# A change to a kernel

A Trainium2 kernel in raw Bass. Each change is traced through the code before it is run; then its result is given, and at the end why.

## The inputs

From the reference program:

~~~python
kernel_name = 'mk_flamingo_gated_d1_seqx_r8_a2ba96'
~~~

The reference program's inputs, by name, type and shape:

~~~text
x: float32 [4, 256, 256]
ctx_1024: float32 [4, 256, 128]
fside_BxSx2_0: float32 [4, 256, 2]
g_xattn: float32 [1]
g_ffn: float32 [1]
L0_xattn_Wq: float32 [256, 256]
L0_xattn_Wkv: float32 [128, 512]
L0_xattn_Wout: float32 [256, 256]
L0_xattn_bout: float32 [256]
L0_ffn_sw1: float32 [2, 256, 176]
L0_ffn_sb1: float32 [2, 176]
L0_ffn_sw2: float32 [2, 176, 256]
L0_ffn_sb2: float32 [2, 256]
L0_ffn_rw1: float32 [32, 256, 176]
L0_ffn_rb1: float32 [32, 176]
L0_ffn_rw2: float32 [32, 176, 256]
L0_ffn_rb2: float32 [32, 256]
L0_ffn_router_w: float32 [256, 32]
L0_ffn_router_b: float32 [32]
~~~

## The kernel

This version passes the check below. Parts that the changes do not touch are left out, as marked.

~~~python
from contextlib import ExitStack
import numpy as np
import concourse.bass as bass
from concourse import mybir
ALU = mybir.AluOpType
ACT = mybir.ActivationFunctionType
AX = mybir.AxisListType
F32 = mybir.dt.float32
F32R = mybir.dt.float32r
BF16 = mybir.dt.bfloat16
P = 128
WARM_UP, WARM_START, WARM_FILL = 7, 11, 6
BANK = 512
def gated_cross_attention_moe(
    nc, x, ctx, pos, g_xattn, g_ffn, wq, wkv, wout, bout,
    sw1, sb1, sw2, sb2, rw1, rb1, rw2, rb2, router_w, router_b, out,
):
    B, N, D = x.shape
    C = ctx.shape[2]
    HD = 8
    H = D // HD
    NT = B * N // P
    TB = N // P
    KD = D // P
    GH = 4
    HR = P // GH
    NG = H // GH
    GROUPS = B * NG
    PAIRS = GROUPS // 2
    SLOT = HR // 2
    TOK = B * N
    HALF = TOK // 2
    SCALE = float(1.0 / np.sqrt(np.float32(HD)))
    EPS = 1e-5
    NS, _, HID = sw1.shape
    NE = rw1.shape[0]
    TOPK = 6
    UNUSED, TAKEN = float(np.float32(-3.0e38)), float(np.float32(3.0e38))
    RT = NE * HID // P
    assert RT * P == NE * HID and HALF == BANK and C == P and NS * HID % P + NE == P
    SFULL, SREST = divmod(NS * HID, P)
    SHT = SFULL + 1
    TILES = SHT + RT
    RING, AHEAD = 5, 2
    SB_ROW = RT
    R_MAX = 3 * HD
    with ExitStack() as keep:
        def sb(name, shape, dt=F32, where=keep):
            return where.enter_context(nc.sbuf_tensor(name, shape, dt))
        def sem(name):
            return keep.enter_context(nc.semaphore(name))
# ... lines 52 to 54 left out
        ident = sb("ident", [P, P])
# ... lines 56 to 74 left out
        attn = sb("attn", [P, NT, D])
# ... lines 76 to 78 left out
        def sa(name, shape, dt=F32):
            return sb(name, shape, dt, early)
# ... lines 81 to 96 left out
        QK = [sa(f"QK{i}", [P, 2, N], F32R) for i in range(RING)]
        QT = [sa(f"QT{i}", [P, N], F32R) for i in range(2)]
        nmax = [sa(f"nmax{i}", [P, TB, GH]) for i in range(2)]
        probs = [sa(f"probs{i}", [P, TB, GH, N]) for i in range(2)]
        oT = [sa(f"oT{i}", [P, N]) for i in range(2)]
        rden = [sa(f"rden{i}", [P, TB, 2, GH]) for i in range(2)]
        Vpairs = Vx[:, :, :, :].rearrange("p n (m s h) r -> p n m s h r", s=2, h=GH)
        attnT = [Vx[:, n].rearrange("p h r -> p (h r)")[:, 0:TB * D].rearrange("p (t k q) -> p t k q", t=TB, k=KD)
                 for n in (0, 3)]
        xn2 = Vx[:, 4:6].rearrange("p a h r -> p (a h r)").rearrange("p (b t d) -> p b t d", b=B, t=TB)
# ... lines 107 to 113 left out
        G = [sb(f"G{i}", [P, TOK]) for i in range(3)]
# ... lines 115 to 130 left out
        gd = nc.dram_tensor("gates_by_expert", [NE, TOK], F32, kind="Internal").ap()
        yT = xT32
        res = attn
        psum = keep.enter_context(nc.psum_tensor("psum", [P, 8, BANK], F32))
        banks = [psum[:, i, :] for i in range(8)]
# ... lines 136 to 152 left out
        t_mm, t_ok, s_mm, s_max, mhi_ok, m_ok, t2_mm, q2_ok, st_mm, exp_ok, pv_mm, o_ok, ot_mm, rd_ok, norm_ok = (
            sem(n) for n in ("t_mm", "t_ok", "s_mm", "s_max", "mhi_ok", "m_ok", "t2_mm", "q2_ok",
                             "st_mm", "exp_ok", "pv_mm", "o_ok", "ot_mm", "rd_ok", "norm_ok"))
        aT_mm, aT_ok, pj_mm, xn2_ok, x2T_mm, x2T_ok, rt_mm, lg_ok, pj_ok, xb_ok = (
            sem(n) for n in ("aT_mm", "aT_ok", "pj_mm", "xn2_ok", "x2T_mm", "x2T_ok", "rt_mm", "lg_ok", "pj_ok", "xb_ok"))
        b1_mm, b1_ok, sub_ok, pexp_ok, gates_ok, gT_mm, gd_st = (
            sem(n) for n in ("b1_mm", "b1_ok", "sub_ok", "pexp_ok", "gates_ok", "gT_mm", "gd_st"))
        gTf_ok = [sem(f"gTf_ok{half}") for half in range(2)]
        g_ld = [sem(f"g_ld{i}") for i in range(len(G))]
        half_ok, ws_hi, ws_ok, h_mm, relu_ok, hh_ok, hl_ok, y_mm, act_sync, pool_sync = (
            sem(n) for n in ("half_ok", "ws_hi", "ws_ok", "h_mm", "relu_ok", "hh_ok", "hl_ok", "y_mm", "act_sync", "pool_sync"))
        hl2_ok, blank_ok = sem("hl2_ok"), sem("blank_ok")
        hu_ok, rhh_ok, rhl_ok = (sem(n) for n in ("hu_ok", "rhh_ok", "rhl_ok"))
        y_done, yb_mm, res_ok, stored = (sem(n) for n in ("y_done", "yb_mm", "res_ok", "stored"))
        xh_ok = [sem(f"xh_ok{half}") for half in range(2)]
        xl_ok = [sem(f"xl_ok{half}") for half in range(2)]
        yT_ok = [sem(f"yT_ok{half}") for half in range(2)]
        A_CT, A_XT, A_Q, A_B1 = banks[0:2], banks[6:8], banks[0:2], banks[7]
        A_KV = [psum[:, 2:4, :], psum[:, 4:6, :]]
        S_BANK, ST_BANK, O_BANK, T_BANK, T2_BANK = banks[0:3], banks[3:5], banks[5], banks[6], banks[7]
        C_AT = [T_BANK] * (B - 1) + [T2_BANK]
        C_PJ = [[T_BANK, T_BANK] for b in range(B - 1)] + [[T2_BANK, T_BANK]]
        C_XT, C_RTT, C_RT = [banks[2], banks[3], banks[4], T_BANK], banks[1], banks[2]
        Y_BANK = banks[0:4]
        H_BANK, GT_BANK = banks[4:8], banks[6:8]
        E_BANK = banks[4:8]
        ATTN_STEPS = [NG * (b + 1) + 5 for b in range(B - 1)]
        PROJ_STEPS = {NG * (b + 1) + 7 + 2 * t: (b, t) for b in range(B - 1) for t in range(TB)}
        SB, STB = len(S_BANK), len(ST_BANK)
        OUT_BANK = [T2_BANK[:, N:2 * N]] * PAIRS
        OUT_BANK[PAIRS - 2] = S_BANK[1][:, 0:N]
        LAST_ST = {GROUPS - 2: [ST_BANK[0], ST_BANK[1], S_BANK[0], S_BANK[1]],
                   GROUPS - 1: [S_BANK[2], ST_BANK[0], ST_BANK[1], S_BANK[0]]}
        def st_bank(g, n):
            return LAST_ST[g][n] if g in LAST_ST else ST_BANK[n % STB]
        xf = x.rearrange("b (t p) d -> p (b t) d", p=P)
        of = out.rearrange("b (t p) d -> p (b t) d", p=P)
        def rows_to_partitions(v, n):
            return v.partition_broadcast(n)
        block = keep.enter_context(nc.Block())
        @block.sync
        def _(sp):
            cf = ctx.rearrange("b (t p) c -> p (b t) c", p=P)
            def load_rows(b):
                sp.dma_start(x_sb[:, TB * b:TB * b + TB, :], xf[:, TB * b:TB * b + TB, :]).then_inc(x_ld[b], 16)
            def load_context(b):
                sp.dma_start(ctx_sb[:, TB * b:TB * b + TB, :], cf[:, TB * b:TB * b + TB, :]).then_inc(ctx_ld[b], 16)
# ... lines 200 to 229 left out
            sp.dma_start(w2s[SREST:P, SFULL, :], rb2).then_inc(ws_ld, 16)
            sp.wait_ge(norm_ok, PAIRS)
            w1v = rw1.rearrange("e (k p) h -> p k e h", p=P)
            w1d = w1[:, :, :].rearrange("p k (e h) -> p k e h", h=HID)
            w2v = rw2.rearrange("e h n -> (e h) n").rearrange("(t p) n -> p t n", p=P)
            def load_first(c, k):
                e0, e1 = c * NE // 2, (c + 1) * NE // 2
                sp.dma_start(w1d[:, k, e0:e1, :], w1v[:, k, e0:e1, :]).then_inc(w_ld[c], 16)
            def load_second(c, k):
                t0, t1 = (c * KD + k) * RT // (2 * KD), (c * KD + k + 1) * RT // (2 * KD)
                sp.dma_start(w2[:, t0:t1, :], w2v[:, t0:t1, :]).then_inc(w_ld[c], 16)
            def load_weights(c):
                for k in range(KD):
                    load_first(c, k)
                for k in range(KD):
                    load_second(c, k)
# ... lines 246 to 272 left out
        def _(pool):
            steps = [0]
            def then(ins):
                steps[0] += 1
                ins.then_inc(pool_step, 1)
                pool.wait_ge(pool_step, steps[0])
# ... lines 279 to 287 left out
            def inverse_root(n, tiles):
                pool.wait_ge(var_ok, n)
                pool.tensor_tensor(rough[:, tiles], veps[:, tiles], halves[:, tiles], ALU.pow).then_inc(root_ok, 1)
# ... lines 291 to 299 left out
            for b in range(B):
                pool.wait_ge(hi_ok, 2 * b + 1)
                rows = slice(TB * b, TB * b + TB)
                q32, k32 = (qk32[b % 2][:, n].rearrange("p t (h d) -> p t h d", d=HD) for n in range(2))
                pool.tensor_tensor(Kx[:, rows, :, 2 * HD:3 * HD], k32, Kx[:, rows, :, 0:HD], ALU.subtract).then_inc(lo_ok, 1)
                pool.wait_ge(hi_ok, 2 * b + 2)
                pool.tensor_tensor(Qx[:, rows, :, HD:2 * HD], q32, Qx[:, rows, :, 0:HD], ALU.subtract).then_inc(lo_ok, 1)
            def residual_with_bias(n):
                if n == 0:
                    pool.wait_ge(act_step, 2)
                    pool.wait_ge(out_w_ld, 64)
                    then(pool.tensor_scalar(bout_sb[:, :], bout_sb[:, :], gx[:, 0:1], None, ALU.mult))
                    pool.wait_ge(xn_ok, NT)
                pool.tensor_tensor(x_sb[:, n, :], x_sb[:, n, :], bout_sb[:, :], ALU.add).then_inc(xb_ok, 1)
            def maxima(g):
                b, n = g // NG, g % NG
                dst = Qx[:, TB * b:TB * b + TB, GH * n:GH * n + GH, :]
                pool.wait_ge(s_max, 4 * g + 4)
                pool.tensor_copy(dst[:, :, :, R_MAX], nmax[g % 2][:, :, :]).then_inc(mhi_ok, 1)
                pool.wait_ge(mhi_ok, g + 1)
                pool.tensor_tensor(dst[:, :, :, R_MAX + 1], nmax[g % 2][:, :, :], dst[:, :, :, R_MAX],
                                   ALU.subtract).then_inc(m_ok, 1)
            def shared_high(t):
                if t == 0:
                    pool.wait_ge(ws_ld, 16 * (KD + 3))
                rows = P if t < SFULL else SREST
                pool.tensor_copy(w1h[t][:, :, 0:rows], w1s[:, :, P * t:P * t + rows]).then_inc(ws_hi, 1)
                pool.tensor_copy(w2h[t][:, :], w2s[:, t, :]).then_inc(ws_hi, 1)
            def shared_low_first(t):
                rows = P if t < SFULL else SREST
                pool.wait_ge(ws_hi, 2 * t + 1)
                pool.tensor_tensor(w1l[t][:, :, 0:rows], w1s[:, :, P * t:P * t + rows], w1h[t][:, :, 0:rows],
                                   ALU.subtract).then_inc(ws_ok, 1)
            def shared_low_second(t):
                pool.wait_ge(ws_hi, 2 * t + 2)
                pool.tensor_tensor(w2l[t][:, :], w2s[:, t, :], w2h[t][:, :], ALU.subtract).then_inc(ws_ok, 1)
# ... lines 336 to 346 left out
            def shared_low_part(u):
                t, half = u // 2, u % 2
                rows = P if t < SFULL else SREST
                cols = slice(half * HALF, (half + 1) * HALF)
                pool.wait_ge(hh_ok, u + 1)
                pool.tensor_tensor(hl[t % 2][0:rows, cols], hr[half][0:rows, :], hh[t % 2][0:rows, cols],
                                   ALU.subtract).then_inc(hl_ok, 1)
            inverse_root(4, slice(0, 2 * TB))
            pool.wait_ge(norm_ok, PAIRS)
            pool.memset(gates[:, :, 0:SREST], 0.0).then_inc(blank_ok, 1)
            inverse_root(5, slice(2 * TB, 3 * TB))
            inverse_root(6, slice(3 * TB, NT))
            pool.wait_ge(xn2_ok, NT)
            for b in (0, 2, 3):
                cols = slice(TB * b * P, TB * (b + 1) * P)
                pool.wait_ge(xh_ok[b // (B // 2)], b % (B // 2) + 1)
                pool.tensor_tensor(xTl[:, :, cols], xT32[:, :, cols], xTh[:, :, cols], ALU.subtract).then_inc(xl_ok[b // (B // 2)], 1)
# ... lines 364 to 387 left out
        def _(act):
            act.dma_start(pos_sb[:, :, :], pos.rearrange("b (t p) a -> p (b t) a", p=P)).then_inc(pos_ld, 16)
            def context(b):
                act.wait_ge(cT_mm, b + 1)
                act.activation(ctxT[:, TB * b:TB * b + TB, :],
                               A_CT[b % 2][:, (b // 2) * TB * P:(b // 2 + 1) * TB * P].rearrange("p (t q) -> p t q", q=P),
                               ACT.Copy).then_inc(cT_ok, 1)
            def normalise_rows(b, dst, done):
                for t in range(TB):
                    n = TB * b + t
                    act.activation(dst[:, t, :], x_sb[:, n, :], ACT.Identity, bias=shift[:, n:n + 1],
                                   scale=rstd[:, n:n + 1]).then_inc(done, 1)
            def evacuate(b):
                act.wait_ge(xT_mm, b + 1)
                act.activation(xnT[:, b], A_XT[b % 2].rearrange("p (t k q) -> p t k q", t=TB, k=KD), ACT.Copy).then_inc(xT_ok, 1)
            context(0)
            context(1)
            act.wait_ge(ang_ok, 1)
            act.activation(trig[:, :, :, :], ang[:, :, :].rearrange("p s (t f) -> p s t f", f=4), ACT.Sin).then_inc(trig_ok, 1)
            def read_values(b):
                act.wait_ge(kv_mm, TB * (b + 1))
                for second in range(2):
                    act.activation(Vpairs[:, TB * b:TB * b + TB, :, second, :, SLOT * second:SLOT * second + HD],
                                   A_KV[b % 2][:, :, D:2 * D].rearrange("p t (m s h d) -> p t m s h d", s=2, h=GH, d=HD)[:, :, :, second],
                                   ACT.Copy).then_inc(v_ok, 1)
            def evacuate_t(i):
                act.wait_ge(t_mm, i + 1)
                act.activation(QK[i % RING][:, :, :], T_BANK[:, :].rearrange("p (a n) -> p a n", a=2), ACT.Copy).then_inc(t_ok, 1)
            def high_parts(b):
                rows = slice(TB * b, TB * b + TB)
                q32, k32 = (qk32[b % 2][:, n].rearrange("p t (h d) -> p t h d", d=HD) for n in range(2))
                act.wait_ge(rot_ok, 2 * b + 1)
                act.activation(Kx[:, rows, :, 0:HD], k32, ACT.Copy).then_inc(hi_ok, 1)
                act.activation(Kx[:, rows, :, HD:2 * HD], k32, ACT.Copy)
                act.wait_ge(rot_ok, 2 * b + 2)
                act.activation(Qx[:, rows, :, 0:HD], q32, ACT.Copy).then_inc(hi_ok, 1)
                act.activation(Qx[:, rows, :, 2 * HD:3 * HD], q32, ACT.Copy).then_inc(qkv_read, 1)
# ... lines 425 to 449 left out
            def exponentials(g, n):
                act.wait_ge(st_mm, 4 * g + n + 1)
                if n == 0 and g >= 2:
                    act.wait_ge(pv_mm, g - 1)
                act.activation(probs[g % 2][:, :, n, :],
                               st_bank(g, n)[:, :].rearrange("p (t q) -> p t q", t=TB),
                               ACT.Exp, scale=SCALE).then_inc(exp_ok, 1)
            def queries_with_max(g):
                act.wait_ge(t2_mm, g + 1)
                act.activation(QT[g % 2][:, :], T2_BANK[:, 0:N], ACT.Copy).then_inc(q2_ok, 1)
            def outputs_copied(p):
                act.wait_ge(pv_mm, 2 * p + 2)
                act.activation(oT[p % 2][:, :], O_BANK[:, 0:N], ACT.Copy).then_inc(o_ok, 1)
            def step(i):
                g, late = i - 2, i - 3
                if i - 1 in ATTN_STEPS:
                    transposed_attention(ATTN_STEPS.index(i - 1))
                if 0 <= late:
                    exponentials(late, 2)
                    exponentials(late, 3)
                if i >= 5 and i % 2:
                    outputs_copied((i - 5) // 2)
                if i + AHEAD < GROUPS:
                    evacuate_t(i + AHEAD)
                if 0 <= g:
                    exponentials(g, 0)
                    exponentials(g, 1)
                if i >= 1:
                    queries_with_max(i - 1)
            def transposed_attention(b):
                act.wait_ge(aT_mm, b + 1)
                if b >= 2:
                    act.wait_ge(pj_mm, TB * (b - 1))
                act.activation(attnT[b % 2], C_AT[b].rearrange("p (t k q) -> p t k q", t=TB, k=KD), ACT.Copy).then_inc(aT_ok, 1)
            for i in range(GROUPS):
                step(i)
            exponentials(GROUPS - 3, 2)
            exponentials(GROUPS - 3, 3)
            queries_with_max(GROUPS - 1)
            exponentials(GROUPS - 2, 0)
            exponentials(GROUPS - 2, 1)
            outputs_copied(PAIRS - 2)
            exponentials(GROUPS - 2, 2)
            exponentials(GROUPS - 2, 3)
            for n in range(4):
                exponentials(GROUPS - 1, n)
            outputs_copied(PAIRS - 1)
            act.wait_ge(norm_ok, PAIRS)
            transposed_attention(B - 1)
            act.wait_ge(b1_ok, 2)
            def shared_relu(u):
                t, half = u // 2, u % 2
                rows = P if t < SFULL else SREST
                act.wait_ge(h_mm, u + 1)
                if t == 1:
                    act.wait_ge(hl_ok, u - 1)
                if t == 2:
                    act.wait_ge(hl2_ok, u - 3)
                act.activation(hr[half][0:rows, :], H_BANK[half][0:rows, :], ACT.Relu,
                               bias=b1half[0:rows, t:t + 1], scale=1.0 / NS).then_inc(relu_ok, 1)
            def shared_high_part(u):
                t, half = u // 2, u % 2
                if t >= 2:
                    act.wait_ge(y_mm, t - 1)
                act.wait_ge(relu_ok, u + 1)
                if t == SFULL:
                    act.wait_ge(gTf_ok[half], 1)
                act.activation(hh[t % 2][:, half * HALF:(half + 1) * HALF], hr[half][:, :],
                               ACT.Copy).then_inc(hh_ok, 1)
            def second_rows(b):
                act.wait_ge(x2T_mm, b + 1)
                cols = slice(TB * b * P, TB * (b + 1) * P)
                act.activation(xT32[:, :, cols].rearrange("p k (t q) -> p k t q", t=TB),
                               C_XT[b].rearrange("p (t k q) -> p k t q", t=TB, k=KD), ACT.Copy).then_inc(x2T_ok, 1)
            def second_rows_high(b):
                cols = slice(TB * b * P, TB * (b + 1) * P)
                act.wait_ge(x2T_ok, b + 1)
                act.activation(xTh[:, :, cols], xT32[:, :, cols], ACT.Copy).then_inc(xh_ok[b // (B // 2)], 1)
            for b in range(B - 1):
                second_rows(b)
            second_rows_high(0)
            second_rows_high(1)
            second_rows_high(2)
            second_rows(B - 1)
            second_rows_high(B - 1)
            act.wait_ge(lgT_mm, B)
            act.activation(lgT[:, :], C_RTT[:, 0:N], ACT.Copy).then_inc(lgT_ok, 1)
            shared_relu(0)
            shared_high_part(0)
# ... lines 539 to 546 left out
            act.wait_ge(hl2_ok, 1)
            act.activation(hr[0][SREST:P, :], GT_BANK[0][SREST:P, :], ACT.Copy).then_inc(gTf_ok[0], 1)
            for u in range(4, 6):
                shared_relu(u)
# ... lines 551 to 564 left out
        def _(dve):
            steps = [0]
            def then(ins):
                steps[0] += 1
                ins.then_inc(dve_step, 1)
                dve.wait_ge(dve_step, steps[0])
            TWO_PI = 2 * np.pi
            C1 = float(np.float32(6.28125))
            C2 = float(np.float32(TWO_PI - 6.28125))
            ROUND = float(1.5 * 2 ** 23)
            PI_BELOW = float(np.nextafter(np.float32(np.pi), np.float32(0)))
# ... lines 576 to 603 left out
            def statistics(first, n):
                for t in range(first, first + n):
                    ins = dve.bn_stats(stats[:, t, :], x_sb[:, t, :])
                return ins
            roots = [0]
            def variances(first, n):
                rows = slice(first, first + n)
                for t in range(first, first + n):
                    ins = dve.bn_aggr(mv[:, t, :], stats[:, t, :])
                then(ins)
                dve.tensor_tensor(veps[:, rows], mv[:, rows, 1], consts[:, 3, NT:NT + n], ALU.add).then_inc(var_ok, 1)
            def inverse_deviations(first, n):
                rows = slice(first, first + n)
                roots[0] += 1
                dve.wait_ge(root_ok, roots[0])
                then(dve.tensor_tensor(newton[:, rows], rough[:, rows], rough[:, rows], ALU.mult))
                then(dve.tensor_tensor(newton[:, rows], newton[:, rows], veps[:, rows], ALU.mult))
                then(dve.scalar_tensor_tensor(out=newton[:, rows], in0=newton[:, rows], scalar=-0.5,
                                              in1=consts[:, 3, 0:n], op0=ALU.mult, op1=ALU.add))
                then(dve.tensor_tensor(rstd[:, rows], rough[:, rows], newton[:, rows], ALU.mult))
            def row_variances(first, n):
                for t in range(first, first + n, TB):
                    dve.wait_ge(x_ld[t // TB], 16)
                    ins = statistics(t, TB)
                then(ins)
                variances(first, n)
            def row_scales(first, n):
                rows = slice(first, first + n)
                inverse_deviations(first, n)
                dve.scalar_tensor_tensor(out=shift[:, rows], in0=mv[:, rows, 0], scalar=-1.0, in1=rstd[:, rows],
                                         op0=ALU.mult, op1=ALU.mult).then_inc(rstd_ok, 1)
            def normalise_rows(b, dst, done):
                for t in range(TB):
                    n = TB * b + t
                    dve.tensor_scalar(dst[:, t, :], x_sb[:, n, :], mv[:, n, 0:1], rstd[:, n:n + 1],
                                      ALU.subtract, ALU.mult).then_inc(done, 1)
            def multiply_turns(b, n, psum):
                rows = slice(TB * b, TB * b + TB)
                c8, s8 = (v[:, rows].rearrange("p t f c -> p t (f c)").unsqueeze(2).to_broadcast([P, TB, H, 8])
                          for v in (cos8, sin8))
                src = psum.rearrange("p t (h d) -> p t h d", d=HD)
                if b >= 2:
                    dve.wait_ge(rot_ok, 2 * (b - 1))
                for part, factor in enumerate((c8, s8)):
                    ins = dve.tensor_tensor(turned[b % 2][:, n, part].rearrange("p t (h d) -> p t h d", d=HD),
                                            src, factor, ALU.mult)
                ins.then_inc(turn_mul, 1)
            def add_turns(b, n):
                pairs = [v.rearrange("p t (m c) -> p (t m) c", c=2)
                         for v in (turned[b % 2][:, n, 0], turned[b % 2][:, n, 1], qk32[b % 2][:, n])]
                dve.wait_ge(turn_mul, 2 * b + 2 - n)
                if b >= 2:
                    dve.wait_ge(qkv_read, b - 1)
                    dve.wait_ge(lo_ok, 2 * (b - 1))
                dve.tensor_tensor(pairs[2][:, :, 0], pairs[0][:, :, 0], pairs[1][:, :, 1], ALU.add)
                dve.tensor_tensor(pairs[2][:, :, 1], pairs[0][:, :, 1], pairs[1][:, :, 0], ALU.add).then_inc(rot_ok, 1)
# ... lines 660 to 669 left out
            for b in range(B):
# ... lines 671 to 682 left out
                if b == B - 1:
                    dve.wait_ge(b1_mm, 1)
                    dve.tensor_copy(b1cols[:, :], A_B1[:, 0:TILES + KD]).then_inc(b1_ok, 1)
                    dve.tensor_scalar(b1half[:, :], A_B1[:, SB_ROW:TILES], 1.0 / NS, None, ALU.mult).then_inc(b1_ok, 1)
            def row_max(i, n):
                if n == 0 and i >= 2:
                    dve.wait_ge(m_ok, i - 1)
                dve.wait_ge(s_mm, 4 * i + n + 1)
                dve.tensor_reduce(nmax[i % 2][:, :, n],
                                  S_BANK[(4 * i + n) % SB][:, :].rearrange("p (t k) -> p t k", t=TB),
                                  AX.X, ALU.max, negate=True).then_inc(s_max, 1)
            def normalise(p):
                b, g = p // (NG // 2), p % (NG // 2)
                o = OUT_BANK[p].rearrange("p (t h s c) -> p t s h c", t=TB, s=2, c=SLOT)
                if p >= 2:
                    dve.wait_ge(norm_ok, p - 1)
                dve.wait_ge(ot_mm, p + 1)
                dve.wait_ge(q2_ok, min(2 * p + 6, GROUPS))
                dve.reciprocal(rden[p % 2][:, :, :, :], o[:, :, :, :, HD]).then_inc(rd_ok, 1)
                dve.wait_ge(rd_ok, p + 1)
                for second in range(2):
                    first = GH * HD * (2 * g + second)
                    dst = attn[:, TB * b:TB * b + TB, first:first + GH * HD].rearrange("p t (h d) -> p t h d", d=HD)
                    ins = dve.tensor_tensor(dst, o[:, :, second, :, 0:HD],
                                            rden[p % 2][:, :, second].unsqueeze(3).to_broadcast([P, TB, GH, HD]), ALU.mult)
                ins.then_inc(norm_ok, 1)
            def residual(b, t):
                n = TB * b + t
                if n == 0:
                    dve.wait_ge(act_step, 2)
                    dve.wait_ge(xb_ok, NT)
                dve.wait_ge(pj_mm, n + 1)
                dve.scalar_tensor_tensor(out=x_sb[:, n, :], in0=C_PJ[b][t][:, t * D:(t + 1) * D],
                                         scalar=gx[:, 0:1], in1=x_sb[:, n, :],
                                         op0=ALU.mult, op1=ALU.add).then_inc(pj_ok, 1)
            def row_statistics(b, t):
                dve.wait_ge(pj_ok, TB * b + t + 1)
                then(statistics(TB * b + t, 1))
            for i in range(GROUPS + 2):
# ... lines 722 to 728 left out
                    row_max(i, 2)
                    row_max(i, 3)
                if i - 1 in PROJ_STEPS:
                    row_statistics(*PROJ_STEPS[i - 1])
                if i == GROUPS:
                    variances(0, 2 * TB)
            inverse_deviations(0, 2 * TB)
            for b in range(2):
                normalise_rows(b, xn2[:, b], xn2_ok)
            normalise(PAIRS - 2)
            normalise(PAIRS - 1)
            residual(B - 2, TB - 1)
            row_statistics(B - 2, TB - 1)
            variances(2 * TB, TB)
            for t in range(TB):
                residual(B - 1, t)
                row_statistics(B - 1, t)
            variances(3 * TB, TB)
            for b in range(B - 2, B):
                inverse_deviations(TB * b, TB)
                normalise_rows(b, xn2[:, b], xn2_ok)
            cols = slice(TB * P, 2 * TB * P)
            dve.wait_ge(xh_ok[0], 2)
            dve.tensor_tensor(xTl[:, :, cols], xT32[:, :, cols], xTh[:, :, cols], ALU.subtract).then_inc(xl_ok[0], 1)
            dve.memset(lg[:, :, NE:], UNUSED)
            dve.wait_ge(rt_mm, 1)
            for t in range(TB):
                dve.tensor_tensor(lg[:, :, 0:NE].rearrange("p (b t) e -> p b t e", t=TB)[:, :, t],
                                  C_RT[:, t * P:(t + 1) * P].rearrange("p (b e) -> p b e", b=B),
                                  rtb_sb[:, :].unsqueeze(1).to_broadcast([P, B, NE]), ALU.add).then_inc(lg_ok, 1)
            def per_expert(v):
                return v.unsqueeze(2).to_broadcast([P, NT, NE])
# ... lines 761 to 773 left out
            then(dve.reciprocal(red[:, 1], red[:, 0]))
            dve.tensor_tensor(gates[:, :, SREST:P], sel[:, :, :], per_expert(red[:, 1]), ALU.mult).then_inc(gates_ok, 1)
            def shared_low_part(u):
                t, half = u // 2, u % 2
                cols = slice(half * HALF, (half + 1) * HALF)
                dve.wait_ge(hh_ok, u + 1)
                dve.tensor_tensor(hl[t % 2][:, cols], hr[half][:, :], hh[t % 2][:, cols],
                                  ALU.subtract).then_inc(hl2_ok, 1)
# ... lines 782 to 788 left out
            with dve.Fori(0, RT // len(G)) as it:
                for j in range(len(G)):
                    k = (SHT + j) % 2
                    for half in range(2):
# ... lines 793 to 796 left out
                        dve.scalar_tensor_tensor(out=hu[2 * (j % 2) + half][:, :], in0=H_BANK[2 * (j % 2) + half],
                                                 scalar=b1cols[:, bass.ds(it * len(G) + j, 1)], in1=G[j][:, cols],
                                                 op0=ALU.add, op1=ALU.mult).then_inc(hu_ok, 1)
                    for half in range(2):
                        cols = slice(half * HALF, (half + 1) * HALF)
# ... lines 802 to 804 left out
            def second_half_rows(half):
                dve.wait_ge(y_done, half + 1)
                dve.tensor_scalar(yT[:, 1, half * HALF:(half + 1) * HALF], Y_BANK[2 + half][:, :],
                                  b1cols[:, TILES + 1:TILES + 2], None, ALU.add).then_inc(yT_ok[half], 1)
# ... lines 809 to 817 left out
        def _(pe):
            pe.wait_ge(ident_ok, 1)
            warmed = [0]
            def keep_warm(n, bank):
                for _ in range(n):
                    ins = pe.matmul(bank[:, 0:P], ident[:, :], ident[:, :], start=True, stop=True)
                ins.then_inc(warm, 1)
                warmed[0] += 1
                pe.wait_ge(warm, warmed[0])
            keep_warm(WARM_UP, A_B1)
            def context_transposed(b):
                pe.wait_ge(ctx_ld[b], 16)
                for t in range(TB):
                    n = ((b // 2) * TB + t) * P
                    ins = pe.transpose(A_CT[b % 2][:, n:n + P], ctx_sb[:, TB * b + t, :], ident[:, :])
                ins.then_inc(cT_mm, 1)
            def transposed_rows(b):
                pe.wait_ge(xn_ok, TB * (b + 1))
                if b >= 2:
                    pe.wait_ge(xT_ok, b - 1)
                for t in range(TB):
                    for k in range(KD):
                        n = (t * KD + k) * P
                        ins = pe.transpose(A_XT[b % 2][:, n:n + P], xn[:, b, t, k * P:(k + 1) * P], ident[:, :])
                ins.then_inc(xT_mm, 1)
            def keys_values(b):
                pe.wait_ge(wkv_ld, 16)
                pe.wait_ge(cT_ok, b + 1)
                if b >= 2:
                    pe.wait_ge(turn_mul, 2 * (b - 2) + 1)
                    pe.wait_ge(v_ok, TB * (b - 1))
                for t in range(TB):
                    pe.matmul(A_KV[b % 2][:, t, :], ctxT[:, TB * b + t, :], wkv_sb[:, :], start=True, stop=True).then_inc(kv_mm, 1)
            def queries(b):
                pe.wait_ge(xT_ok, b + 1)
                pe.wait_ge(cT_ok, B)
                pe.wait_ge(wq_ld, 16)
                if b >= 2:
                    pe.wait_ge(turn_mul, 2 * (b - 1))
                for t in range(TB):
                    for k in range(KD):
                        ins = pe.matmul(A_Q[b % 2][:, t * D:(t + 1) * D], xnT[:, b, t, k, :], wq_sb[:, k, :],
                                        start=(k == 0), stop=(k == KD - 1))
                ins.then_inc(q_mm, 1)
# ... lines 862 to 898 left out
            def pairs(*calls):
                for half in range(TB):
                    for call in calls:
                        call(half)
            def score(i, n):
                h = slice(HR * n, HR * n + HR)
                def call(qt):
                    if qt == 0 and n == 0:
                        pe.wait_ge(t_ok, i + 1)
                    if qt == 0 and 4 * i + n >= SB:
                        pe.wait_ge(s_max, 4 * i + n - SB + 1)
                    ins = pe.matmul(S_BANK[(4 * i + n) % SB][:, qt * N:(qt + 1) * N], QK[i % RING][h, 0, qt * P:(qt + 1) * P],
                                    QK[i % RING][h, 1, :], start=True, stop=True)
                    if qt == TB - 1:
                        ins.then_inc(s_mm, 1)
                return call
            def shifted_score(i, n):
                h = slice(HR * n, HR * n + HR)
                def call(kt):
                    if kt == 0 and n == 0:
                        pe.wait_ge(q2_ok, i + 1)
                    if kt == 0 and i < GROUPS - 2 and 4 * i + n >= STB:
                        pe.wait_ge(exp_ok, 4 * i + n - STB + 1)
                    if kt == 0 and i == GROUPS - 2 and n < STB:
                        pe.wait_ge(exp_ok, 4 * i + n - STB + 1)
                    if kt == 0 and i == GROUPS - 1 and n:
                        pe.wait_ge(exp_ok, 4 * i + n - GH)
                    ins = pe.matmul(st_bank(i, n)[:, kt * N:(kt + 1) * N],
                                    QK[i % RING][h, 1, kt * P:(kt + 1) * P], QT[i % 2][h, :], start=True, stop=True)
                    if kt == TB - 1:
                        ins.then_inc(st_mm, 1)
                return call
            def transposed_with_max(i):
                b, g = i // NG, i % NG
                pe.wait_ge(m_ok, i + 1)
                if i:
                    pe.wait_ge(q2_ok, i)
                if i >= 6 and i % 2 == 0:
                    pe.wait_ge(norm_ok, (i - 4) // 2)
                for t in range(TB):
                    ins = pe.transpose(T2_BANK[:, t * P:(t + 1) * P].bitcast(F32R),
                                       Qx[:, TB * b + t, GH * g:GH * g + GH, :].rearrange("p h r -> p (h r)"),
                                       ident_r[:, :])
                ins.then_inc(t2_mm, 1)
            def values(i):
                b, g = i // NG, i % NG
                second = i % 2
                pe.wait_ge(exp_ok, 4 * i + 4)
                if i and not second:
                    pe.wait_ge(o_ok, i // 2)
                for kt in range(TB):
                    for h in range(GH):
                        ins = pe.matmul(O_BANK[HR * h:HR * h + HR, 0:N], Vx[:, TB * b + kt, GH * g + h, :], probs[i % 2][:, kt, h, :],
                                        start=(kt == 0 and not second), stop=(kt == TB - 1 and bool(second)),
                                        skip_group_check=True)
                ins.then_inc(pv_mm, 1)
            def outputs(p):
                pe.wait_ge(o_ok, p + 1)
                pe.wait_ge(q2_ok, min(2 * p + 5, GROUPS))
                if p:
                    pe.wait_ge(norm_ok, min(p, PAIRS - 2))
                for t in range(TB):
                    ins = pe.transpose(OUT_BANK[p][:, t * P:(t + 1) * P], oT[p % 2][:, t * P:(t + 1) * P], ident[:, :])
                ins.then_inc(ot_mm, 1)
            pe.wait_ge(pads_ok, 2)
            pe.wait_ge(xT_ok, 3)
            transposes(0)
            queries(3)
            pe.wait_ge(bias_ld, 48)
# ... lines 968 to 970 left out
            for k in range(KD):
                pe.matmul(A_B1[:, TILES + k:TILES + k + 1], sb2_sb[:, k * P:(k + 1) * P], mean[:, :], start=True, stop=True)
            pe.transpose(A_B1[:, 0:TILES], b1rows[:, :], ident[0:TILES, 0:TILES]).then_inc(b1_mm, 1)
            transposes(1)
            pe.wait_ge(turn_mul, 2 * (B - 1))
            pe.wait_ge(v_ok, TB * (B - 1))
            keep_warm(WARM_START, A_KV[0][:, 0])
            pe.wait_ge(v_pads_ok, 1)
            pe.wait_ge(turn_mul, 2 * B)
            pe.wait_ge(v_ok, NT)
            pe.wait_ge(b1_ok, 2)
            def attention_transposed(b):
                pe.wait_ge(norm_ok, NG // 2 * (b + 1))
                if b < B - 1:
                    pe.wait_ge(t_ok, min(ATTN_STEPS[b] + AHEAD + 1, GROUPS))
                if b:
                    pe.wait_ge(pj_ok, TB * b)
                for t in range(TB):
                    for k in range(KD):
                        n = (t * KD + k) * P
                        ins = pe.transpose(C_AT[b][:, n:n + P], attn[:, TB * b + t, k * P:(k + 1) * P], ident[:, :])
                ins.then_inc(aT_mm, 1)
            def output_projection(b, t):
                if t == 0:
                    pe.wait_ge(out_w_ld, 64)
                    pe.wait_ge(aT_ok, b + 1)
                if b < B - 1:
                    pe.wait_ge(t_ok, min(NG * (b + 1) + 7 + 2 * t + AHEAD + 1, GROUPS))
                    if t:
                        pe.wait_ge(pj_ok, TB * b + t)
                for k in range(KD):
                    ins = pe.matmul(C_PJ[b][t][:, t * D:(t + 1) * D], attnT[b % 2][:, t, k, :], wout_sb[:, k, :],
                                    start=(k == 0), stop=(k == KD - 1))
                ins.then_inc(pj_mm, 1)
            for i in range(GROUPS):
                shifted, weighted = i >= 2, i >= 3
# ... lines 1007 to 1032 left out
            outputs(PAIRS - 3)
            transposed_with_max(GROUPS - 1)
            pe.wait_ge(s_max, 4 * GROUPS)
            pairs(*(shifted_score(GROUPS - 2, n) for n in range(GH)))
            values(GROUPS - 3)
            pairs(*(shifted_score(GROUPS - 1, n) for n in range(GH)))
            pe.wait_ge(pj_ok, TB * (B - 2) + 1)
            keep_warm(3, T_BANK)
            values(GROUPS - 2)
            outputs(PAIRS - 2)
            keep_warm(2, T_BANK)
            values(GROUPS - 1)
            outputs(PAIRS - 1)
            output_projection(B - 2, TB - 1)
            attention_transposed(B - 1)
            keep_warm(2, S_BANK[0])
            for t in range(TB):
                output_projection(B - 1, t)
            def second_rows_transposed(b):
                pe.wait_ge(xn2_ok, TB * (b + 1))
                for t in range(TB):
                    for k in range(KD):
                        n = (t * KD + k) * P
                        ins = pe.transpose(C_XT[b][:, n:n + P], xn2[:, b, t, k * P:(k + 1) * P], ident[:, :])
                ins.then_inc(x2T_mm, 1)
            def router_scores(b):
                pe.wait_ge(x2T_ok, b + 1)
                for k in range(KD):
                    ins = pe.matmul(C_RTT[NE * b:NE * b + NE, 0:N], rtw_sb[:, k, :],
                                    xT32[:, k, N * b:N * b + N], start=(k == 0), stop=(k == KD - 1))
                ins.then_inc(lgT_mm, 1)
            def hidden(t, k2, rows, halves=(0, 1), pair=0, r=None):
                for half in halves:
                    u = t * 2 + half
                    if r is None:
                        if t:
                            pe.wait_ge(relu_ok, u - 1)
                    elif isinstance(r, int) and r == 0:
                        pe.wait_ge(relu_ok, 2 * SHT - 1 + half)
                    elif isinstance(r, int) and r == 1:
                        pe.wait_ge(gTf_ok[half], 1)
                    else:
                        pe.wait_ge(hu_ok, r * 2 + half - 3)
                    pe.wait_ge(ws_ok, t * 2 + 1)
                    cols = slice(half * HALF, (half + 1) * HALF)
                    parts = [(w, v, k) for w, v in ((w1h, xTh), (w1l, xTh), (w1h, xTl)) for k in range(KD)]
                    for n, (w, v, k) in enumerate(parts):
                        if isinstance(t, int) and t == 0 and n in (0, 2 * KD):
                            pe.wait_ge((xl_ok if n else xh_ok)[half], B // 2)
                        ins = pe.matmul(H_BANK[2 * pair + half][0:rows, :], w[k2][:, k, 0:rows], v[:, k, cols],
                                        start=(n == 0), stop=(n == len(parts) - 1))
                    ins.then_inc(h_mm, 1)
# ... lines 1085 to 1094 left out
                    for k in range(KD):
                        wc = slice(k * P, (k + 1) * P)
                        for n, (w, v) in enumerate(((w2h, hh), (w2l, hh), (w2h, hl))):
                            ins = pe.matmul(Y_BANK[2 * k + half], w[k2][0:rows, wc], v[t % 2 if isinstance(t, int) else k2][0:rows, cols],
                                            start=(first and n == 0), stop=(last and n == 2), skip_group_check=True)
                return ins
            second_rows_transposed(0)
            second_rows_transposed(1)
            router_scores(0)
            router_scores(1)
            keep_warm(2, O_BANK)
            second_rows_transposed(B - 2)
            router_scores(B - 2)
            second_rows_transposed(B - 1)
            hidden(0, 0, P, halves=(0,))
            router_scores(B - 1)
            pe.wait_ge(lgT_ok, 1)
            for t in range(TB):
                ins = pe.transpose(C_RT[:, t * P:(t + 1) * P], lgT[:, t * P:(t + 1) * P], ident[:, :])
            ins.then_inc(rt_mm, 1)
            hidden(0, 0, P, halves=(1,))
            pe.wait_ge(lg_ok, TB)
            def gates_transposed(half):
                for c in range(NT // 2):
                    ins = pe.transpose(GT_BANK[half][:, c * P:(c + 1) * P], gates[:, half * (NT // 2) + c, :], ident[:, :])
                ins.then_inc(gT_mm, 1)
# ... lines 1121 to 1147 left out
_INS = ['x', 'ctx_1024', 'fside_BxSx2_0', 'g_xattn', 'g_ffn', 'L0_xattn_Wq', 'L0_xattn_Wkv', 'L0_xattn_Wout',
        'L0_xattn_bout', 'L0_ffn_sw1', 'L0_ffn_sb1', 'L0_ffn_sw2', 'L0_ffn_sb2', 'L0_ffn_rw1', 'L0_ffn_rb1',
        'L0_ffn_rw2', 'L0_ffn_rb2', 'L0_ffn_router_w', 'L0_ffn_router_b']
_OUTS = [((4, 256, 256), 'float32')]
def kernel(**inputs):
# ... lines 1153 to 1158 left out
    for name in _INS:
        a = _np.ascontiguousarray(inputs[name])
        arrays[f"in_{name}_dram"] = a
        args.append(nc.dram_tensor(f"in_{name}_dram", a.shape, _mybir.dt.from_np(a.dtype), kind="ExternalInput").ap())
    for i, (shape, dtype) in enumerate(_OUTS):
        dt = _mybir.dt.from_np(_np.dtype(dtype))
        args.append(nc.dram_tensor(f"out_{i}_dram", shape, dt, kind="ExternalOutput").ap())
# ... lines 1166 to 1170 left out
~~~

## The check

Each version is built for the chip and then run in the instruction-level simulator with its race detector on. The run must end, and the outputs must be finite and agree with the reference within bounds. A version can fail by a data race, a semaphore race, a deadlock, NaN or inf, wrong values, a read of memory that it has not written, or a refusal by the build. The simulator fills memory that was never written with NaN and refuses most reads of bytes that still belong to an earlier tile.

## Change 1, to the kernel above

~~~diff
--- before.py
+++ after.py
@@ -161,6 +161,7 @@
         g_ld = [sem(f"g_ld{i}") for i in range(len(G))]
         half_ok, ws_hi, ws_ok, h_mm, relu_ok, hh_ok, hl_ok, y_mm, act_sync, pool_sync = (
             sem(n) for n in ("half_ok", "ws_hi", "ws_ok", "h_mm", "relu_ok", "hh_ok", "hl_ok", "y_mm", "act_sync", "pool_sync"))
+        norm0_ok = sem("norm0_ok")
         hl2_ok, blank_ok = sem("hl2_ok"), sem("blank_ok")
         hu_ok, rhh_ok, rhl_ok = (sem(n) for n in ("hu_ok", "rhh_ok", "rhl_ok"))
         y_done, yb_mm, res_ok, stored = (sem(n) for n in ("y_done", "yb_mm", "res_ok", "stored"))
@@ -172,15 +173,14 @@
         S_BANK, ST_BANK, O_BANK, T_BANK, T2_BANK = banks[0:3], banks[3:5], banks[5], banks[6], banks[7]
         C_AT = [T_BANK] * (B - 1) + [T2_BANK]
         C_PJ = [[T_BANK, T_BANK] for b in range(B - 1)] + [[T2_BANK, T_BANK]]
-        C_XT, C_RTT, C_RT = [banks[2], banks[3], banks[4], T_BANK], banks[1], banks[2]
+        C_XT, C_RTT, C_RT = [banks[1], banks[2], banks[4], T_BANK], banks[3], banks[2]
         Y_BANK = banks[0:4]
         H_BANK, GT_BANK = banks[4:8], banks[6:8]
         E_BANK = banks[4:8]
         ATTN_STEPS = [NG * (b + 1) + 5 for b in range(B - 1)]
         PROJ_STEPS = {NG * (b + 1) + 7 + 2 * t: (b, t) for b in range(B - 1) for t in range(TB)}
         SB, STB = len(S_BANK), len(ST_BANK)
-        OUT_BANK = [T2_BANK[:, N:2 * N]] * PAIRS
-        OUT_BANK[PAIRS - 2] = S_BANK[1][:, 0:N]
+        OUT_BANK = T2_BANK[:, N:2 * N]
         LAST_ST = {GROUPS - 2: [ST_BANK[0], ST_BANK[1], S_BANK[0], S_BANK[1]],
                    GROUPS - 1: [S_BANK[2], ST_BANK[0], ST_BANK[1], S_BANK[0]]}
         def st_bank(g, n):
@@ -352,9 +352,9 @@
                 pool.tensor_tensor(hl[t % 2][0:rows, cols], hr[half][0:rows, :], hh[t % 2][0:rows, cols],
                                    ALU.subtract).then_inc(hl_ok, 1)
             inverse_root(4, slice(0, 2 * TB))
+            inverse_root(5, slice(2 * TB, 3 * TB))
             pool.wait_ge(norm_ok, PAIRS)
             pool.memset(gates[:, :, 0:SREST], 0.0).then_inc(blank_ok, 1)
-            inverse_root(5, slice(2 * TB, 3 * TB))
             inverse_root(6, slice(3 * TB, NT))
             pool.wait_ge(xn2_ok, NT)
             for b in (0, 2, 3):
@@ -494,8 +494,6 @@
             for n in range(4):
                 exponentials(GROUPS - 1, n)
             outputs_copied(PAIRS - 1)
-            act.wait_ge(norm_ok, PAIRS)
-            transposed_attention(B - 1)
             act.wait_ge(b1_ok, 2)
             def shared_relu(u):
                 t, half = u // 2, u % 2
@@ -525,10 +523,19 @@
                 cols = slice(TB * b * P, TB * (b + 1) * P)
                 act.wait_ge(x2T_ok, b + 1)
                 act.activation(xTh[:, :, cols], xT32[:, :, cols], ACT.Copy).then_inc(xh_ok[b // (B // 2)], 1)
-            for b in range(B - 1):
-                second_rows(b)
+            def last_transposed_attention(t):
+                act.wait_ge(aT_mm, B + t)
+                if t == 0:
+                    act.wait_ge(pj_mm, TB * (B - 2))
+                act.activation(attnT[(B - 1) % 2][:, t], C_AT[B - 1][:, t * D:(t + 1) * D].rearrange("p (k q) -> p k q", k=KD),
+                               ACT.Copy).then_inc(aT_ok, 1)
+            second_rows(0)
+            for t in range(TB):
+                last_transposed_attention(t)
+            second_rows(1)
             second_rows_high(0)
             second_rows_high(1)
+            second_rows(2)
             second_rows_high(2)
             second_rows(B - 1)
             second_rows_high(B - 1)
@@ -693,7 +700,7 @@
                                   AX.X, ALU.max, negate=True).then_inc(s_max, 1)
             def normalise(p):
                 b, g = p // (NG // 2), p % (NG // 2)
-                o = OUT_BANK[p].rearrange("p (t h s c) -> p t s h c", t=TB, s=2, c=SLOT)
+                o = OUT_BANK.rearrange("p (t h s c) -> p t s h c", t=TB, s=2, c=SLOT)
                 if p >= 2:
                     dve.wait_ge(norm_ok, p - 1)
                 dve.wait_ge(ot_mm, p + 1)
@@ -732,21 +739,35 @@
                     row_statistics(*PROJ_STEPS[i - 1])
                 if i == GROUPS:
                     variances(0, 2 * TB)
+            def last_normalise():
+                p = PAIRS - 1
+                g = p % (NG // 2)
+                o = OUT_BANK.rearrange("p (t h s c) -> p t s h c", t=TB, s=2, c=SLOT)
+                dve.wait_ge(norm_ok, p - 1)
+                dve.wait_ge(ot_mm, p + 1)
+                dve.reciprocal(rden[p % 2][:, :, :, :], o[:, :, :, :, HD]).then_inc(rd_ok, 1)
+                dve.wait_ge(rd_ok, p + 1)
+                for t in range(TB):
+                    dst = attn[:, TB * (B - 1) + t, 2 * GH * HD * g:2 * GH * HD * (g + 1)]
+                    dve.tensor_tensor(dst.rearrange("p (s h d) -> p s h d", s=2, d=HD), o[:, t, :, :, 0:HD],
+                                      rden[p % 2][:, t].unsqueeze(3).to_broadcast([P, 2, GH, HD]),
+                                      ALU.mult).then_inc(norm_ok if t else norm0_ok, 1)
             inverse_deviations(0, 2 * TB)
             for b in range(2):
                 normalise_rows(b, xn2[:, b], xn2_ok)
             normalise(PAIRS - 2)
-            normalise(PAIRS - 1)
             residual(B - 2, TB - 1)
             row_statistics(B - 2, TB - 1)
             variances(2 * TB, TB)
+            last_normalise()
+            inverse_deviations(2 * TB, TB)
+            normalise_rows(B - 2, xn2[:, B - 2], xn2_ok)
             for t in range(TB):
                 residual(B - 1, t)
                 row_statistics(B - 1, t)
             variances(3 * TB, TB)
-            for b in range(B - 2, B):
-                inverse_deviations(TB * b, TB)
-                normalise_rows(b, xn2[:, b], xn2_ok)
+            inverse_deviations(3 * TB, TB)
+            normalise_rows(B - 1, xn2[:, B - 1], xn2_ok)
             cols = slice(TB * P, 2 * TB * P)
             dve.wait_ge(xh_ok[0], 2)
             dve.tensor_tensor(xTl[:, :, cols], xT32[:, :, cols], xTh[:, :, cols], ALU.subtract).then_inc(xl_ok[0], 1)
@@ -956,9 +977,9 @@
                 pe.wait_ge(o_ok, p + 1)
                 pe.wait_ge(q2_ok, min(2 * p + 5, GROUPS))
                 if p:
-                    pe.wait_ge(norm_ok, min(p, PAIRS - 2))
+                    pe.wait_ge(norm_ok, p)
                 for t in range(TB):
-                    ins = pe.transpose(OUT_BANK[p][:, t * P:(t + 1) * P], oT[p % 2][:, t * P:(t + 1) * P], ident[:, :])
+                    ins = pe.transpose(OUT_BANK[:, t * P:(t + 1) * P], oT[p % 2][:, t * P:(t + 1) * P], ident[:, :])
                 ins.then_inc(ot_mm, 1)
             pe.wait_ge(pads_ok, 2)
             pe.wait_ge(xT_ok, 3)
@@ -979,21 +1000,25 @@
             pe.wait_ge(turn_mul, 2 * B)
             pe.wait_ge(v_ok, NT)
             pe.wait_ge(b1_ok, 2)
+            def attention_tile_transposed(b, t):
+                for k in range(KD):
+                    n = (t * KD + k) * P
+                    ins = pe.transpose(C_AT[b][:, n:n + P], attn[:, TB * b + t, k * P:(k + 1) * P], ident[:, :])
+                return ins
             def attention_transposed(b):
                 pe.wait_ge(norm_ok, NG // 2 * (b + 1))
-                if b < B - 1:
-                    pe.wait_ge(t_ok, min(ATTN_STEPS[b] + AHEAD + 1, GROUPS))
+                pe.wait_ge(t_ok, min(ATTN_STEPS[b] + AHEAD + 1, GROUPS))
                 if b:
                     pe.wait_ge(pj_ok, TB * b)
                 for t in range(TB):
-                    for k in range(KD):
-                        n = (t * KD + k) * P
-                        ins = pe.transpose(C_AT[b][:, n:n + P], attn[:, TB * b + t, k * P:(k + 1) * P], ident[:, :])
+                    ins = attention_tile_transposed(b, t)
                 ins.then_inc(aT_mm, 1)
             def output_projection(b, t):
                 if t == 0:
                     pe.wait_ge(out_w_ld, 64)
                     pe.wait_ge(aT_ok, b + 1)
+                if b == B - 1:
+                    pe.wait_ge(aT_ok, B + t)
                 if b < B - 1:
                     pe.wait_ge(t_ok, min(NG * (b + 1) + 7 + 2 * t + AHEAD + 1, GROUPS))
                     if t:
@@ -1036,18 +1061,10 @@
             pairs(*(shifted_score(GROUPS - 2, n) for n in range(GH)))
             values(GROUPS - 3)
             pairs(*(shifted_score(GROUPS - 1, n) for n in range(GH)))
-            pe.wait_ge(pj_ok, TB * (B - 2) + 1)
-            keep_warm(3, T_BANK)
             values(GROUPS - 2)
+            output_projection(B - 2, TB - 1)
             outputs(PAIRS - 2)
-            keep_warm(2, T_BANK)
             values(GROUPS - 1)
-            outputs(PAIRS - 1)
-            output_projection(B - 2, TB - 1)
-            attention_transposed(B - 1)
-            keep_warm(2, S_BANK[0])
-            for t in range(TB):
-                output_projection(B - 1, t)
             def second_rows_transposed(b):
                 pe.wait_ge(xn2_ok, TB * (b + 1))
                 for t in range(TB):
@@ -1061,6 +1078,19 @@
                     ins = pe.matmul(C_RTT[NE * b:NE * b + NE, 0:N], rtw_sb[:, k, :],
                                     xT32[:, k, N * b:N * b + N], start=(k == 0), stop=(k == KD - 1))
                 ins.then_inc(lgT_mm, 1)
+            second_rows_transposed(0)
+            outputs(PAIRS - 1)
+            second_rows_transposed(1)
+            pe.wait_ge(pj_ok, TB * (B - 1))
+            pe.wait_ge(norm0_ok, 1)
+            attention_tile_transposed(B - 1, 0).then_inc(aT_mm, 1)
+            pe.wait_ge(norm_ok, PAIRS)
+            attention_tile_transposed(B - 1, 1).then_inc(aT_mm, 1)
+            for t in range(TB):
+                output_projection(B - 1, t)
+            second_rows_transposed(2)
+            for b in range(B - 1):
+                router_scores(b)
             def hidden(t, k2, rows, halves=(0, 1), pair=0, r=None):
                 for half in halves:
                     u = t * 2 + half
@@ -1098,16 +1128,10 @@
                             ins = pe.matmul(Y_BANK[2 * k + half], w[k2][0:rows, wc], v[t % 2 if isinstance(t, int) else k2][0:rows, cols],
                                             start=(first and n == 0), stop=(last and n == 2), skip_group_check=True)
                 return ins
-            second_rows_transposed(0)
-            second_rows_transposed(1)
-            router_scores(0)
-            router_scores(1)
-            keep_warm(2, O_BANK)
-            second_rows_transposed(B - 2)
-            router_scores(B - 2)
             second_rows_transposed(B - 1)
+            keep_warm(4, O_BANK)
+            router_scores(B - 1)
             hidden(0, 0, P, halves=(0,))
-            router_scores(B - 1)
             pe.wait_ge(lgT_ok, 1)
             for t in range(TB):
                 ins = pe.transpose(C_RT[:, t * P:(t + 1) * P], lgT[:, t * P:(t + 1) * P], ident[:, :])
~~~

### Trace

1. The hunks in order.
 - Semaphore `norm0_ok` is added.
 - `C_XT` becomes banks 1, 2, 4, 6; `C_RTT` becomes bank 3; `C_RT` stays bank 2. `OUT_BANK` becomes `T2_BANK[:, N:2 * N]` (bank 7, columns 256:512) for all pairs.
 - Pool: `inverse_root(5, ...)` moves ahead of `pool.wait_ge(norm_ok, PAIRS)`.
 - ACT: `act.wait_ge(norm_ok, PAIRS)` and `transposed_attention(B - 1)` go; `last_transposed_attention(t)` sits between `second_rows(0)` and `second_rows(1)`; `second_rows(2)` moves behind the high parts of 0 and 1.
 - DVE: `normalise` uses the single `OUT_BANK`; `last_normalise` increments `norm0_ok` after t=0 and `norm_ok` after t=1; the later calls are reordered.
 - PE: `outputs` waits `norm_ok` p. The attention transpose is split by tile, and the projection of batch 3 waits `aT_ok` B + t. The tail is reordered, several `keep_warm` calls are removed, and `keep_warm(4, O_BANK)` is added.

2. Sizes: B=4, N=D=256, P=128, so TB=KD=2, H=32, NG=8, GROUPS=32, PAIRS=16. The router slices `C_RTT[NE * b:...]` over four batches. No printed buffer grows. One semaphore is added; the full count of semaphores is partly left out.

3. Does `outputs(14)` still have its bank to itself? It waits `o_ok` 15, `q2_ok` min(33, 32)=32 and `norm_ok` 14. ACT's last read of `T2_BANK[:, 0:N]` is `queries_with_max(31)`, which gives `q2_ok` 32. DVE's `normalise(13)` gives `norm_ok` 14. `outputs(15)` waits `norm_ok` 15, from `normalise(14)`. Both are closed by `pe.wait_ge(norm_ok, p)`.

4. Deadlock around the projection of (2, 1). It waits `t_ok` min(36, 32)=32 and `pj_ok` 5. The removed `pe.wait_ge(pj_ok, TB * (B - 2) + 1)` was also 5 and stood before `values(30)`, so nothing later is demanded. DVE's `residual(2, 1)` needs `pj_mm` 6, which this call supplies before `outputs(14)`. `normalise(14)` needs `ot_mm` 15, issued next. `last_normalise` needs `ot_mm` 16, from `outputs(15)`, which follows `second_rows_transposed(0)` and its `xn2_ok` 2; DVE meets that before `normalise(14)`. No cycle appears.

5. Pool: `inverse_root(5)` waits `var_ok` 5, from `variances(2 * TB, TB)`, which DVE runs before `last_normalise`. The gates memset still stands behind `norm_ok` 16, and the count is 15 from `normalise` plus one from t=1. Closed.

6. `second_rows_transposed(0)` writes bank 1 while old scores may be live? `values(31)` stands before it and waits `exp_ok` 128, which covers `exponentials(30, 3)` on S_BANK[1]; `s_max` 128 was waited earlier. Banks 2, 3 and 4 are covered by the same count. Closed.

7. `second_rows(0)` on ACT now writes `xT32` before `norm_ok` reaches 16. Could `xT32` share bytes with `oT[1]` or `rden[1]`, which are still in use? Its allocation is left out, so nothing is concluded from it. Of the other attention buffers, the last PE reads precede `x2T_mm` 1 in PE order, and the Trainium skill states that matmuls complete in program order.

8. Tile split: `last_normalise` runs two DVE instructions reading `o[:, t, :, :, 0:HD]`, with o in bank 7. After t=0, `norm0_ok` becomes 1. DVE then goes straight on to t=1, which reads bank 7, columns 384:512. PE waits
 `pe.wait_ge(pj_ok, TB * (B - 1))` (6, already met by `residual(2, 1)`) and
 `pe.wait_ge(norm0_ok, 1)`, then issues `attention_tile_transposed(B - 1, 0)` into `C_AT[3] = T2_BANK`, columns 0:256, also bank 7.
 Is anything holding PE until t=1 has finished? `pe.wait_ge(norm_ok, PAIRS)` comes only after that tile's transposes. The columns are disjoint, so no byte is damaged by address. All 128 partitions take part on both sides, though, so bank and quadrants coincide. The Trainium skill's PSUM page states that a TensorE write and a VectorE read on one bank and quadrant at once collide even on disjoint columns, and that ordering must go by bank. These two accesses have no order.

9. Is the overlap likely in time? DVE starts t=1 right behind t=0. PE has only the semaphore between it and its first transpose, so its write can easily land while t=1 streams its 64 elements per partition. The printed code orders just such accesses elsewhere: `transposed_with_max` waits `norm_ok` before touching columns 0:256 while `OUT_BANK` holds 256:512, and `output_projection` waits `pj_ok, TB * b + t` before writing the other half of T_BANK.

10. The next pair: tile 0's transposes give `aT_mm` 4. ACT's `last_transposed_attention(0)` then reads bank 7, columns 0:256. PE waits only `norm_ok` 16 before tile 1 writes columns 256:512 of bank 7, with no wait on `aT_ok`. This is a second unordered pair in one bank.

11. A third: the projection (3, 0) waits `aT_ok` 4, raised after ACT's t=0 read. It writes `C_PJ[3][0] = T2_BANK[:, 0:256]` while ACT's t=1 read of columns 256:512 may run, since `aT_ok` 5 is required only for (3, 1). Bytes are again disjoint and the bank is shared.

12. The remaining counts. `act.wait_ge(aT_mm, B + t)` needs 4 and 5; three earlier transposes plus two tiles give 5. `attnT[1]` is reused after `pj_mm` 4, so batch 1's projection is done. `C_XT[3]` on bank 6 waits `xn2_ok` 8, which follows `residual(3, 1)`.
 `hidden(0, 0, P, halves=(0,))` writes bank 4, which ACT reads in `second_rows(2)`. `xh_ok[0]` no longer covers that read, but `router_scores(3)` ahead of it waits `x2T_ok` 4. `C_RT` on bank 2 comes behind `lgT_ok`, later than `second_rows(1)`. These hold.

13. Operands: the new ACT copy reads fp32 PSUM and writes an SBUF view `[P, KD, 128]`, shapes matching. The DVE product has one PSUM tensor and one SBUF tensor, which is legal. Values and semaphore counts are consistent, and no deadlock was found.

14. Weighing: the unordered bank 7 accesses of steps 8, 10 and 11 are the fault. Step 8 is met first and overlaps on an ordinary schedule. The forecast is a PSUM bank conflict, reported as a race before any value is compared. The remaining doubt is whether disjoint columns are let through.

Verdict before the run: it fails with a data race (chance of passing: 24 in 100).

### Result

The version failed with a data race.

~~~text
PsumBankConflict: PSUM bank conflict (core 0): PE WRITE(psum) and the earlier DVE READ(psum) both use PSUM bank 7, partitions 0-31, and nothing orders them: the earlier instruction is DVE instruction #290 and engine PE is only synchronized with DVE instructions through #289.
Prior Instruction I-1844 : DVE TensorTensor out=[dt.float32@attn_set+1984:[[2048, 128], [1, 64]]] in=[dt.float32@psum_set+3968:[[4096, 128], [16, 2], [32, 4], [1, 8]], dt.float32@rden1_set+8:[[16, 128], [1, 8], [0, 8]]] op=AluOpType.mult  update:S[norm_ok]++1
Current Instruction I-3765 :  PE Matmult wait:S[norm0_ok]>=1 out=[dt.float32@psum_set+3584:[[4096, 128], [1, 128]]] in=[dt.float32@ident_set:[[128, 128], [1, 128]], dt.float32@attn_set+1536:[[2048, 128], [1, 128]]] start_tensor_calc=True stop_tensor_calc=True is_transpose=True tile_size=(128, 128) tile_position=(0, 0) 
~~~

## Trying a fix

Step 8 found this: PE's Matmult waits `norm0_ok` and writes `psum_set+3584` in bank 7, unordered with DVE #290, the t=1 read at +3968. Steps 10 and 11 name further pairs. A repair must separate the banks; a wait for `norm_ok` 16 would close only the first.

~~~diff
--- before.py
+++ after.py
@@ -172,5 +172,5 @@
         A_KV = [psum[:, 2:4, :], psum[:, 4:6, :]]
         S_BANK, ST_BANK, O_BANK, T_BANK, T2_BANK = banks[0:3], banks[3:5], banks[5], banks[6], banks[7]
-        C_AT = [T_BANK] * (B - 1) + [T2_BANK]
+        C_AT = [[T_BANK] * TB for b in range(B - 1)] + [[S_BANK[0], ST_BANK[0]]]
         C_PJ = [[T_BANK, T_BANK] for b in range(B - 1)] + [[T2_BANK, T_BANK]]
         C_XT, C_RTT, C_RT = [banks[1], banks[2], banks[4], T_BANK], banks[3], banks[2]
@@ -481,5 +481,5 @@
                 if b >= 2:
                     act.wait_ge(pj_mm, TB * (b - 1))
-                act.activation(attnT[b % 2], C_AT[b].rearrange("p (t k q) -> p t k q", t=TB, k=KD), ACT.Copy).then_inc(aT_ok, 1)
+                act.activation(attnT[b % 2], C_AT[b][0].rearrange("p (t k q) -> p t k q", t=TB, k=KD), ACT.Copy).then_inc(aT_ok, 1)
             for i in range(GROUPS):
                 step(i)
@@ -528,5 +528,5 @@
                 if t == 0:
                     act.wait_ge(pj_mm, TB * (B - 2))
-                act.activation(attnT[(B - 1) % 2][:, t], C_AT[B - 1][:, t * D:(t + 1) * D].rearrange("p (k q) -> p k q", k=KD),
+                act.activation(attnT[(B - 1) % 2][:, t], C_AT[B - 1][t][:, t * D:(t + 1) * D].rearrange("p (k q) -> p k q", k=KD),
                                ACT.Copy).then_inc(aT_ok, 1)
             second_rows(0)
@@ -1004,5 +1004,5 @@
                 for k in range(KD):
                     n = (t * KD + k) * P
-                    ins = pe.transpose(C_AT[b][:, n:n + P], attn[:, TB * b + t, k * P:(k + 1) * P], ident[:, :])
+                    ins = pe.transpose(C_AT[b][t][:, n:n + P], attn[:, TB * b + t, k * P:(k + 1) * P], ident[:, :])
                 return ins
             def attention_transposed(b):
~~~

Tile 0 moves to bank 0 and tile 1 to bank 3, both free after `exp_ok` 128 and `s_max` 128. Projection (3, 0) enters bank 7 after `norm_ok` 16, with no ACT read left there; router scores enter bank 3 after `aT_ok` 5. No count changes. The doubt is the left-out placement of `xT32` against `oT[1]` and `rden[1]`, and any left-out use of `C_AT`; a pass is likely. Chance of passing: 85 in 100.

The patched version passed the check.

The pass confirms that disjoint banks cure the fault with no added wait; the patched version was not run on a chip. "A repair must separate the banks" is too strong: `norm_ok` 16 before tile 0, `aT_ok` 4 before tile 1 and `aT_ok` 5 before projection (3, 0) would also order the pairs, at the cost of overlap. The patch keeps the split. No run tested the pairs of steps 10 and 11 alone. The forecast's doubts rested on left-out lines.

## Why change 1 failed

The deciding rule comes from the Trainium skill's PSUM page: order is needed per bank and quadrant, disjoint columns included. That page measures a hardware error and mostly wrong read data, so the same is to be expected on a chip if the two overlap (not run).

Before the change, `attention_transposed` waited `norm_ok` for 16 ahead of both tiles, so every read by `normalise` was over. One `aT_ok` increment likewise followed ACT's read of both tiles.

The trace in hindsight. The forecast was right. Step 8 decided it, and the run settles the doubt in step 14: disjoint columns are not let through.

Step 7 is false in "Of the other attention buffers, the last PE reads precede `x2T_mm` 1": PE reads `attn` in both `attention_tile_transposed(B - 1, ...)` calls and `attnT[1]` in `output_projection(B - 1, t)`, all after `second_rows_transposed(0)`. Its `xT32` question rested on left-out lines; so did the semaphore total in step 2.

Step 3 is also wrong to call `queries_with_max(31)` ACT's last read of `T2_BANK[:, 0:N]`: in the failing version `last_transposed_attention(0)` reads those columns later, as step 10 says. That read waits `aT_mm` 4, which PE gives after `outputs(15)`, so step 3's conclusion stands.

Steps 10 and 11 named further unordered pairs, which the message does not report. The patched version has neither: tile 0 uses bank 0, tile 1 bank 3, and projection (3, 0) bank 7.

To carry over. When a whole-tile step is split and a new semaphore releases the consumer after the first part, check whether any access of the released engine, read or write, shares a PSUM bank and quadrant with any access that another engine has still to make, even in other columns, with nothing to order the two.
